# A change to a kernel

A Trainium2 kernel in raw Bass. Each change is traced through the code before it is run; then its result is given, and at the end why.

## The inputs

From the reference program:

~~~python
kernel_name = 'mk_xattn_ffn_d2_seqx_r8_ec6e37'
~~~

The reference program's inputs, by name, type and shape:

~~~text
x: float32 [4, 512, 128]
ctx_1024: float32 [4, 154, 128]
mask_BxS2_if0: int32 [4, 154]
L0_xattn_Wk: float32 [128, 128]
L0_xattn_bk: float32 [128]
L0_xattn_Wv: float32 [128, 128]
L0_xattn_bv: float32 [128]
L0_xattn_Wq: float32 [128, 128]
L0_xattn_bq: float32 [128]
L0_xattn_Woff: float32 [80, 128]
L0_xattn_boff: float32 [80]
L0_xattn_Wo: float32 [128, 128]
L0_xattn_bo: float32 [128]
L0_ffn_gate_w: float32 [32, 128]
L0_ffn_w1: float32 [32, 128, 96]
L0_ffn_w3: float32 [32, 128, 96]
L0_ffn_w2: float32 [32, 96, 128]
L0_ffn_e_bias: float32 [32]
L1_xattn_Wq: float32 [16, 128, 8]
L1_xattn_bq: float32 [16, 8]
L1_xattn_Wk: float32 [16, 128, 8]
L1_xattn_bk: float32 [16, 8]
L1_xattn_Wv: float32 [16, 128, 8]
L1_xattn_bv: float32 [16, 8]
L1_xattn_gamma: float32 [128]
L1_xattn_beta: float32 [128]
L1_ffn_gate_W: float32 [8, 128]
L1_ffn_W_gate: float32 [8, 512, 128]
L1_ffn_W_up: float32 [8, 512, 128]
L1_ffn_W_down: float32 [8, 128, 512]
~~~

## The kernel

This version passes the check below. Parts that the changes do not touch are left out, as marked.

~~~python
import math
from collections import namedtuple
from contextlib import ExitStack
import concourse.bass as bass
from concourse import mybir
F32 = mybir.dt.float32
F32R = mybir.dt.float32r
BF16 = mybir.dt.bfloat16
I32 = mybir.dt.int32
U32 = mybir.dt.uint32
ALU = mybir.AluOpType
ACT = mybir.ActivationFunctionType
AX_X = mybir.AxisListType.X
P = 128
B, S, D = 4, 512, 128
M = 154
H, HD = 16, 8
NK = 5
QT = S // P
GH = 4
NG = H // GH
HK = H * NK
CW = 162
E0, I0, K0 = 32, 96, 4
# ... lines 25 to 27 left out
EPS = 1e-5
EXP_FLOOR = -87.33654
NT = B * QT
TOKENS = B * S
STEPS = NG * NK
ALL_STEPS = B * STEPS
# ... lines 34 to 42 stand in the diff
PT_BANK = (7, 1)
SHIFT_USES = (("xn0", 0), ("xn0", 1), ("xn0", 2), ("xn1", 0), ("xn0", 3), ("xn1", 1), ("xn1", 2))
# ... lines 45 to 52 left out
POST_USES = ("ctxT", "y", "xnT", "lg", "rank")
T0 = K0 * TOKENS // P + E0
REGION = TOKENS + P
XS_ROWS = E0 * REGION + T0 * P
# ... lines 57 to 59 left out
KV_BANKS = (7, 5)
# ... lines 61 to 105 left out
EXPERT_LOADS = 8
# ... lines 107 to 109 left out
TABLE_IN_RANGE = "the tile table is made on the chip: row sums of tile counts bounded by the shapes, and an expert held to the last one"
# ... lines 111 to 115 left out
    def tick(self, ins):
        self.n += 1
        return ins.then_inc(self.sem, 1)
# ... lines 119 to 121 left out
    def link(self, ins):
        self.tick(ins)
        self.settle()
def seq_kernel(nc, a, out):
    ctx = ExitStack()
    with ctx:
        def sb(name, shape, dt=F32, where=ctx):
# ... lines 129 to 131 left out
        PS = ctx.enter_context(nc.psum_tensor("PS", [P, 8, 512], F32))
        index = nc.dram_tensor("index", [2, HK, S], BF16).ap()
# ... lines 134 to 137 left out
        ident = sb("ident", [P, P])
        pcol = sb("pcol", [P, 8 + GH])
# ... lines 140 to 149 left out
        wo = sb("wo", [D, D])
# ... lines 151 to 163 left out
        gw0 = sb("gw0", [D, E0])
        eb0 = sb("eb0", [P, E0])
        gw1 = sb("gw1", [D, E1])
        irow = sb("irow", [P, P])
        irowb = sb("irowb", [P, P], BF16)
        upper = sb("upper", [P, P])
        upperb = sb("upperb", [P, P], BF16)
        onesb = sb("onesb", [P, P], BF16)
        ebase = sb("ebase", [P, E0])
        cx = sb("cx", [D, B, CW])
        XR = sb("XR", [P, NT, D])
        CST = sb("CST", [P, NT, E1])
        xn1 = sb("xn1", [P, 2, QT, D])
        w0all = sb("w0all", [P, NT, K0])
        row0 = sb("row0", [P, NT, K0], I32)
        yrow0 = sb("yrow0", [P, NT, K0], I32)
        rowf = sb("rowf", [P, NT, K0])
        chosen = sb("chosen", [P, NT, K0])
        efill = sb("efill", [P, E0])
        efilli = sb("efilli", [1, E0], I32)
        nil = sb("nil", [P, D])
        def norm(n):
            return Norm(sb("st" + n, [P, QT, 6]), sb("mv" + n, [P, QT, 2]), sb("var" + n, [P, QT]), sb("log" + n, [P, QT]),
                        sb("rstd" + n, [P, QT]), sb("shift" + n, [P, QT]))
        NA, NB, NC = norm("a"), norm("b"), norm("c")
# ... lines 189 to 209 left out
        dxg = ssb("dxg", [P, 2, NG, NK, QT * GH])
        pk = ssb("pk", [P, NK, 2, QT * GH, HD])
        vv = ssb("vv", [P, 3, QT * GH, HD, NK, 2])
        first_tabs = [vv[:, i].rearrange("p q c k s -> p (q c k s)")[:, 0:S] for i in range(2)]
        pkr = ssb("pkr", [P, NK, 2, QT * GH])
        sc = ssb("sc", [P, NK, QT * GH])
        ee = ssb("ee", [P, NK, QT * GH])
        coef = ssb("coef", [P, 2, QT * GH, NK, 2])
        sm = ssb("sm", [P, 3, QT * GH])
        ctok = ssb("ctok", [P, QT, D])
        ctxT = ssb("ctxT", [D, S])
        xn1T = ctxT
        rsc = ssb("rsc", [P, QT, E0])
        rbi = ssb("rbi", [P, QT, E0])
        rmx = ssb("rmx", [P, QT, 8])
        rix = ssb("rix", [P, QT, 8], U32)
        rif = ssb("rif", [P, QT, 8])
        roh = ssb("roh", [P, QT, K0, E0])
        rtmp = ssb("rtmp", [P, QT, K0, E0])
        rmask = ssb("rmask", [P, QT + 1, E0], BF16)
        rsum = ssb("rsum", [P, 2, QT])
        rpos = ssb("rpos", [P, QT, E0])
# ... lines 232 to 234 left out
        Kbd = ksb("Kbd", [P, B, NG, GH, 160], F32R)
# ... lines 236 to 248 left out
            ktmp = sb("ktmp", [P, 2 * B, NG // 2, M], F32, key_ctx)
            khi = sb("khi", [P, 2 * B, NG // 2, M], F32R, key_ctx)
# ... lines 251 to 259 left out
        w0h = psb("w0h", [D, E0 * 2 * I0], F32R)
        with ExitStack() as raw_ctx:
            w0r = sb("w0r", [D, E0 * 2 * I0], F32, raw_ctx)
        w0l = psb("w0l", [D, E0 * 2 * I0], F32R)
# ... lines 264 to 277 left out
        att = asb("att", [P, 2, QT, D])
# ... lines 279 to 335 left out
        names = """consts_in late_in experts0_in consts_made experts0_high experts0_low
            var0 rs0 shifts_ready xn0_ready bias_added tails prep_ps prep_read index_ready index_out tab_f tab_split tab_ready
            t2_ready oh_in0 oh_in1 oh_in2 oh_in3 oh_in4 oh_tail oh_main g_ps g_ev pt_ps pt_used vv_used sc_in sc_exp
# ... lines 339 to 345 stand in the diff
            expert_in experts1_split picked ranked tiles_made lanes_made owners_made tile_table_ps tile_table_made
# ... lines 347 to 362 left out
        def post_use(b, use):
            return len(POST_USES) * b + POST_USES.index(use)
        def piece(n, pieces):
            width = E0 * 2 * I0 // pieces
            return slice(n * width, (n + 1) * width)
        def steps():
            for g in range(ALL_STEPS + STEPS + POST_LAST + 1 - STEPS):
                yield g
# ... lines 371 to 377 stand in the diff
            sp.dma_start(XR[:, 0:QT], a["x"][0:1].rearrange("a (t p) d -> p (a t) d", p=P)).then_inc(s["consts_in"], 16)
            consts = [(ident[:], a["ident"]), (wq0[:], a["wq0"]), (bq0[:], a["bq0"]), (bcol[:], a["bcol"]), (cx[:], a["cx"]),
# ... lines 380 to 423 left out
            def load_tile(i):
                if i % 4 == 0:
                    _, rows4[:] = nc.values_load_multi_w_load_instructions(tabi[0:1, 0, i:i + 4], [mybir.EngineType.SP], min_val=0, max_val=XS_ROWS - P,
                                                                              skip_runtime_bounds_check_because=TABLE_IN_RANGE)
                sp.dma_start(x0[:, i % XB0, :], xs[bass.ds(rows4[i % 4], P)]).then_inc(s["tile_in%d" % (i % XB0 // 2)], 16)
            sp.wait_ge(s["tables_made"], 1)
            for e in range(0, E0 // 2, 4):
                _, rows = nc.values_load_multi_w_load_instructions(efilli[0:1, e:e + 4], [mybir.EngineType.SP], min_val=0, max_val=XS_ROWS - P)
                for row in rows:
                    sp.dma_start(xs[bass.ds(row, P)], nil[:]).then_inc(s["fill_out"], 16)
            sp.wait_ge(s["fill_out"], 16 * (E0 + EXPERT_LOADS))
# ... lines 435 to 441 stand in the diff
            for m in range(XPAIRS, PAIRS):
                sp.wait_ge(s["x0_ps"], m - XPAIRS + 1)
# ... lines 444 to 471 left out
        def _(pool):
# ... lines 473 to 477 left out
            c = Steps(pool, s["pool_step"])
# ... lines 479 to 484 left out
                        pool.tensor_copy(ctail[:, i, :].rearrange("p (r j) -> p r j", j=GH), src).then_inc(s["tails"], 1)
# ... lines 486 to 495 left out
                    pool.tensor_tensor(rows, rows, bo[:].unsqueeze(1).to_broadcast([P, QT, D]), ALU.add).then_inc(s["bias_added"], 1)
# ... lines 497 to 525 left out
                pool.tensor_tensor(w[:, :, 1, :], w[:, :, 0, :], d, ALU.mult).then_inc(s["coef_ready"], 1)
            def weigh_values(q, half, g):
                pool.wait_ge(s["coef_ready"], q + 1)
                pool.wait_ge(s["vv_used"], NK * (q + 1))
                pool.wait_ge(s["oh_main"], min(g + OH_LEAD + 1, ALL_STEPS))
                mine = slice(half * QT * GH // 2, (half + 1) * QT * GH // 2)
                w = coef[:, q % 2, mine].rearrange("p q k s -> p q (k s)").unsqueeze(2).to_broadcast([P, QT * GH // 2, HD, NK * 2])
                v = vv[:, q % 3, mine].rearrange("p q c k s -> p q c (k s)")
# ... lines 534 to 555 stand in the diff
                    prep(b, n)
# ... lines 557 to 567 stand in the diff
            def gather_results(b, n):
                if b:
                    pool.wait_ge(s["x2_ready"], b)
# ... lines 571 to 587 left out
                    pool.tensor_tensor(rows, rows, y[:, :, 0], ALU.add).then_inc(s["x2_ready"], 1)
# ... lines 589 to 643 left out
                    scatter(i - 2)
# ... lines 645 to 654 stand in the diff
                    last = act.activation(to[:, t, :], src[:, t, :], ACT.Identity, bias=nrm.shift[:, t:t + 1], scale=nrm.rstd[:, t:t + 1])
                return last
            def prep(b, n):
                rows = XR[:, b * QT:(b + 1) * QT]
# ... lines 659 to 672 left out
            def keys(i):
                act.wait_ge(s["k_ps"], i + 1)
                for j in range(2):
                    g = 2 * (i % 2) + j
                    src, bias = PS[:, KV_BANKS[i % 2], j * 256:j * 256 + M], bqk1[:, 1, g:g + 1]
# ... lines 678 to 683 stand in the diff
            def post(b, n):
                if n == 9:
                    act.wait_ge(s["post_ps"], post_use(b, "ctxT") + 1)
# ... lines 687 to 695 stand in the diff
                if n == 15:
                    act.wait_ge(s["post_ps"], post_use(b, "xnT") + 1)
                    act.copy(xn1T[:], PS[:, 0, :]).then_inc(s["post_read"], 1)
                if n == 16:
                    act.wait_ge(s["post_ps"], post_use(b, "lg") + 1)
                    act.activation(rsc[:], PS[:, 3, 0:QT * E0].rearrange("p (t e) -> p t e", t=QT), ACT.Exp, scale=-1.0)\
                       .then_inc(s["post_read"], 1)
# ... lines 703 to 711 stand in the diff
                act.wait_ge(s["oh_in%d" % slot], 32 * (g // SLOTS_OH + 1))
                logs.link(act.activation(tail, tail, ACT.Abs, bias=pcol[:, 1:2], scale=-1.0))
                act.activation(tail, tail, ACT.Relu, bias=pcol[:, 6:7], scale=-1.0).then_inc(s["oh_tail"], 1)
# ... lines 715 to 720 left out
            for g in steps():
# ... lines 722 to 740 left out
                preps, posts = parts(g)
# ... lines 742 to 745 left out
                if g >= HIGH_FIRST and (g - HIGH_FIRST) % 3 == 0 and (g - HIGH_FIRST) // 3 < HIGH_PIECES:
# ... lines 747 to 762 stand in the diff
                if m >= 2:
                    act.wait_ge(s["gu_ps"], m - 1)
                act.copy(x0h[:, m % 2, :], PS[:, 0, 0:2 * P]).then_inc(s["x0h_ready"], 1)
# ... lines 766 to 831 left out
            for r in range(FRONT_FIRST, PERIOD * (B - 1) + BACK_LAST + 1):
# ... lines 833 to 836 left out
                for b in range(B):
# ... lines 838 to 840 left out
                    if q == -8:
                        act.wait_ge(s["side_ps"], SIDE["xn2T", b, 0] + 1)
                        act.copy(pnT[:], PS[:, 4, :]).then_inc(s["side_read"], 1)
# ... lines 844 to 850 stand in the diff
                        act.wait_ge(s["side_ps"], SIDE["xn3T", b, 0] + 1)
                        act.copy(xn3T[:], PS[:, 4, :]).then_inc(s["side_read"], 1)
# ... lines 853 to 903 left out
        def _(dve):
# ... lines 905 to 914 left out
            def norm_apply(nrm, src, to, x, n):
                dve.wait_ge(s["rs" + x], n)
                for t in range(QT):
                    last = dve.tensor_scalar(to[:, t, :], src[:, t, :], nrm.mv[:, t, 0:1], nrm.rstd[:, t:t + 1], ALU.subtract, ALU.mult)
                return last
            def norm_shift(nrm, x, n):
                dve.wait_ge(s["rs" + x], n)
                dve.scalar_tensor_tensor(out=nrm.shift[:], in0=nrm.mv[:, :, 0], scalar=-1.0, in1=nrm.rstd[:], op0=ALU.mult, op1=ALU.mult)\
                   .then_inc(s["shifts_ready"], 1)
# ... lines 924 to 994 left out
            def post(b, n):
                rows = XR[:, b * QT:(b + 1) * QT]
                if n == 11:
                    dve.wait_ge(s["post_ps"], post_use(b, "y") + 1)
                    dve.wait_ge(s["bias_added"], b + 1)
# ... lines 1000 to 1016 stand in the diff
                    for t in range(QT):
                        last = dve.max(rmx[:, t, :], rbi[:, t, :])
                    c.link(last)
                if n == 19:
# ... lines 1021 to 1024 left out
                    c.link(dve.tensor_tensor(roh[:], irow[:, 0:E0].unsqueeze(1).unsqueeze(1).to_broadcast([P, QT, K0, E0]),
                                             rif[:, :, 0:K0].unsqueeze(3).to_broadcast([P, QT, K0, E0]), ALU.is_equal))
                if n == 20:
                    with nc.allow_low_precision("sums of zeros and ones, at most one"):
                        dve.reduce_sum(rmask[:, 0:QT, :], roh[:].rearrange("p t k e -> p t e k"), AX_X).then_inc(s["mask_ready"], 1)
                    c.link(dve.tensor_tensor(rtmp[:], roh[:], rsc[:].unsqueeze(2).to_broadcast([P, QT, K0, E0]), ALU.mult))
                if n == 21:
                    w = w0all[:, b * QT:(b + 1) * QT, :]
                    c.link(dve.reduce_sum(w, rtmp[:], AX_X))
                    c.link(dve.reduce_sum(rsum[:, 0, :], w, AX_X))
                    c.link(dve.reciprocal(rsum[:, 1, :], rsum[:, 0, :]))
                    c.tick(dve.tensor_tensor(w, w, rsum[:, 1, :].unsqueeze(2).to_broadcast([P, QT, K0]), ALU.mult))
                if n == 23:
                    dve.wait_ge(s["post_ps"], post_use(b, "rank") + 1)
# ... lines 1039 to 1052 stand in the diff
            def peak(q):
                dve.wait_ge(s["sc_raw"], q + 1)
                dve.reduce_max(sm[:, 0, :], sc[:].rearrange("p k q -> p q k"), AX_X).then_inc(s["peak_ready"], 1)
# ... lines 1056 to 1059 left out
            def combine(q):
                b, g = divmod(q, NG)
                dve.wait_ge(s["vw_ready"], 2 * (q + 1))
                if g == 0 and b:
# ... lines 1064 to 1069 stand in the diff
                slot = g % SLOTS_OH
                dve.wait_ge(s["oh_in%d" % slot], 32 * (g // SLOTS_OH + 1))
                main = oh[:, slot, 0:GH, :]
                dve.tensor_scalar(main, main, pcol[:, 0:1], None, ALU.is_equal).then_inc(s["oh_main"], 1)
            for g in range(OH_LEAD):
                one_hot(g)
            for g in steps():
# ... lines 1077 to 1080 left out
                if 0 <= m < ALL_STEPS:
# ... lines 1082 to 1087 left out
                       .then_inc(s["pt_used"], 1)
# ... lines 1089 to 1108 stand in the diff
            c.link(dve.tensor_tensor(tn[:, 0, :], efill[:], ebase[:], ALU.subtract))
# ... lines 1110 to 1124 left out
            dve.tensor_copy(tabi[:], PS[0:1, 1, 0:2 * P].rearrange("p (v i) -> p v i", v=2)).then_inc(s["tables_made"], 1)
            ids = chosen[:].rearrange("p t k -> p (t k)")
# ... lines 1127 to 1142 stand in the diff
                shape = [P, NT * K0 // 2, E0]
# ... lines 1144 to 1231 left out
            for r in range(FRONT_FIRST, PERIOD * (B - 1) + BACK_LAST + 1):
# ... lines 1233 to 1242 left out
                for b in reversed(range(B)):
# ... lines 1244 to 1255 left out
                    if q == 16 and b == B - 1:
                        y = att[:, b % 2]
                        for t in range(QT):
# ... lines 1259 to 1272 stand in the diff
                        norm_stats(c, NC, rows, "var3")
# ... lines 1274 to 1435 left out
        def _(pe):
# ... lines 1437 to 1483 left out
            def keys(i):
                b, n = divmod(i, 2)
                if i == 0:
                    pe.wait_ge(s["vv_used"], ALL_STEPS)
                if i >= 2:
                    pe.wait_ge(s["k_ev"], i - 1)
                for j in range(2):
                    g = 2 * n + j
                    last = pe.matmul(PS[:, KV_BANKS[i % 2], j * 256:j * 256 + M], wk1[:, g * P:(g + 1) * P], cx[:, b, 1:1 + M],
                                     start=True, stop=True)
                last.then_inc(s["k_ps"], 1)
            def values(b):
                if b >= 2:
                    pe.wait_ge(s["v_ev"], b - 1)
                bank = PS[:, VALUE_BANKS[b % 2], :]
                pe.matmul(bank, cx[:, b, 1:1 + P], wv1[:], start=True, stop=False)
                pe.matmul(bank, vrow[:, 1:1 + P], bv1[:], start=False, stop=True).then_inc(s["v_ps"], 1)
            def post(b, n):
# ... lines 1502 to 1506 left out
                if n == 10:
                    if b == 0:
                        pe.wait_ge(s["late_in"], 16 * N_LATE)
                    pe.wait_ge(s["post_read"], post_use(b, "ctxT") + 1)
# ... lines 1511 to 1518 stand in the diff
                        last = pe.transpose(PS[:, 0, t * P:(t + 1) * P], xn1[:, b % 2, t, :], ident[:])
                    last.then_inc(s["post_ps"], 1)
                if n == 16:
                    pe.wait_ge(s["post_read"], post_use(b, "xnT") + 1)
# ... lines 1523 to 1531 stand in the diff
                        pe.wait_ge(s["consts_made"], 7)
                    pe.matmul(PS[:, 3, P:P + (QT + 1) * E0], upperb[:], rmask[:].rearrange("p t e -> p (t e)"), start=True, stop=False,
                              skip_group_check=True)
                    for t in range(QT):
                        o = PS[:, 3, P + (t + 1) * E0:P + (QT + 1) * E0].rearrange("p (t e) -> p t e", e=E0)
# ... lines 1537 to 1547 stand in the diff
                o = PS[:, 5 + g % 2, :]
                if n == 0:
# ... lines 1550 to 1573 left out
            for g in steps():
# ... lines 1575 to 1578 left out
                preps, posts = parts(g)
                for b, n in preps:
# ... lines 1581 to 1586 stand in the diff
            last.then_inc(s["columns_turned"], 1)
# ... lines 1588 to 1599 left out
                last.then_inc(s["x0_ps"], 1)
# ... lines 1601 to 1607 stand in the diff
            def experts_of(m):
                _, e = nc.values_load_multi_w_load_instructions(tabi[0:1, 1, 2 * m:2 * m + 4], [mybir.EngineType.PE], min_val=0, max_val=E0 - 1,
                                                              skip_runtime_bounds_check_because=TABLE_IN_RANGE)
# ... lines 1611 to 1659 left out
            def maxima(b, j):
                for n, (kind, g, t) in enumerate(MAX_UNITS):
                    if n // 2 - 1 != j:
                        continue
# ... lines 1664 to 1670 stand in the diff
                        pe.wait_ge(s["v_ev"], 2 * B)
# ... lines 1672 to 1852 left out
    a["irow"] = np.tile(np.arange(P, dtype=f), (P, 1))
# ... lines 1854 to 1884 left out
    a["eb0"] = np.tile(w["L0_ffn_e_bias"][None], (P, 1))
# ... lines 1886 to 1911 left out
~~~

## The check

Each version is built for the chip and then run in the instruction-level simulator with its race detector on. The run must end, and the outputs must be finite and agree with the reference within bounds. A version can fail by a data race, a semaphore race, a deadlock, NaN or inf, wrong values, a read of memory that it has not written, or a refusal by the build. The simulator fills memory that was never written with NaN and refuses most reads of bytes that still belong to an earlier tile. The race detector takes semaphore waits and drains, with what follows from them, as order. Queue order serves between TensorE's matmuls and transposes, except in the row-tile case below; on another engine it does not order a compute instruction's write after an earlier compute instruction's read, whatever the distance. It also counts as data races, when nothing orders them, two engines on one PSUM bank and 32-partition quadrant, reads included; two matmuls from different row tiles of one tiling mode into one bank and quadrant; and two Pool instructions in which different Q7 cores both read or both write the same 16 partitions, the cores being counted from each operand's start partition. A wait on an engine's compute instruction covers its earlier compute instructions. Most reads of SBUF or PSUM bytes last written under another tensor's name are refused, padding included.

## Change 1, to the kernel above

~~~diff
--- before.py
+++ after.py
@@ -34,9 +34,12 @@
 PREP_SLOTS = 17
 OH_LEAD = 2
 SCATTER_FIRST = 24
-POST_SLOTS = {11: [9], 12: [10], 13: [11], 14: [13], 15: [14], 16: [15], 17: [16], 18: [17], 19: [19], 20: [20], 21: [21, 22],
-              22: [23]}
-POST_SLOTS.update({SCATTER_FIRST - 1 + n: [SCATTER_FIRST + n] for n in range(16)})
+POST_SLOTS = {11: [9], 12: [10], 13: [11], 14: [13], 15: [14], 16: [15], 17: [16], 18: [17, 19], 19: [20], 20: [22], 21: [23],
+              22: [21]}
+SCATTER_SLOT = 22
+for _n in range(16):
+    POST_SLOTS.setdefault(SCATTER_SLOT + _n, []).append(SCATTER_FIRST + _n)
+HALVES = (slice(0, 2), slice(2, 4))
 POST_LAST = max(POST_SLOTS)
 HIGH_FIRST, HIGH_PIECES, LOW_PIECES = 44, 8, 4
 SLOTS_OH = 5
@@ -339,7 +342,7 @@
             pkr_ready sc_raw peak_ready share_ready coef_ready vw_ready comb_done post_ps post_read var1 rs1 xn1_ready scored mask_ready rows_made
             tables_made fill_out yrows_made table_ready columns_turned tile_in0 tile_in1 tile_in2 tile_in3 tile_in4 tile_in5
             x0_ps x0h_ready x0l_ready gu_ps s0_ready h0_ready hT0_ps hT0_ready y0_ps y0_ready tile_out0 tile_out1 tile_out2
-            zeros_made tailsp k_ps k_ev v_ps v_ev kbd_ready gathered0 gathered1 gathered2 gathered3 gathered4 gathered5 scattered0 scattered1 scattered2 x2_ready xn2_ready side_ps side_read
+            zeros_made k_ps k_ev v_ps v_ev key_sums kbd_ready gathered0 gathered1 gathered2 gathered3 gathered4 gathered5 scattered0 scattered1 scattered2 x2_ready xn2_ready side_ps side_read
             q_made mx_ps mx_used nm_ready s_a s_b s_c e_a e_b e_c ot_ps ot_ev
             att_normed att_scaled beta_added x3_ready var3 rs3 xn3_ready xrows_out
             pool_step dve_step act_step x_sum out_in
@@ -371,7 +374,7 @@
         def parts(g):
             b, n = divmod(g, STEPS)
             preps = [(b + 1, n)] if b + 1 < B and n < PREP_SLOTS else []
-            posts = [(b - d, part) for d in (2, 1) if 0 <= b - d < B for part in POST_SLOTS.get(n + STEPS * (d - 1), ())]
+            posts = [(b - d, part) for d in (2, 1) if 0 <= b - d < B - 1 for part in POST_SLOTS.get(n + STEPS * (d - 1), ())]
             return preps, posts
         @block.sync
         def _(sp):
@@ -435,7 +438,7 @@
             for j in range(2):
                 sp.wait_ge(s["scattered%d" % j], SCATTERED[j])
             sp.wait_ge(s["tables_made"], 2)
-            sp.wait_ge(s["kbd_ready"], 2 * B)
+            sp.wait_ge(s["kbd_ready"], 4 * B)
             rows4 = []
             for i in range(XB0):
                 load_tile(i)
@@ -534,22 +537,22 @@
                 pool.tensor_tensor(v, v, w, ALU.mult).then_inc(s["vw_ready"], 1)
             def scatter_rows(b, n):
                 t, k = divmod(n, K0)
-                pool.wait_ge(s["rows_made"], b + 1)
+                pool.wait_ge(s["rows_made"], b + 1 if b < B - 1 else B + t // 2)
                 pool.indirect_dma_start(xs[:], bass.IndirectOffsetOnAxis(ap=row0[:, QT * b + t, k:k + 1], axis=0),
                                         xn1[:, b % 2, t, :], None).then_inc(s["scattered%d" % (b % 2)], 16)
             for n in FIRST_POOL:
                 prep(0, n)
             for g in steps():
                 q, k = divmod(g - 2, NK)
-                if k == 0 and 1 <= q <= B * NG:
+                if k == 0 and 1 <= q < B * NG:
                     lower_scores(q - 1)
-                if k == 2 and 1 <= q <= B * NG:
+                if k == 2 and 1 <= q < B * NG:
                     weights(q - 1)
-                if k == 3 and 1 <= q <= B * NG:
+                if k == 3 and 1 <= q < B * NG:
                     weigh_values(q - 1, 0, g)
-                if k == 4 and 1 <= q <= B * NG:
+                if k == 4 and 1 <= q < B * NG:
                     weigh_values(q - 1, 1, g)
-                if k == 4 and 0 <= q < B * NG:
+                if k == 4 and 0 <= q < B * NG - 1:
                     raw_scores(q)
                 preps, posts = parts(g)
                 for b, n in preps:
@@ -557,11 +560,13 @@
                 for b, n in posts:
                     if n >= SCATTER_FIRST:
                         scatter_rows(b, n - SCATTER_FIRST)
+            for n in range(QT * K0):
+                scatter_rows(B - 1, n)
             for z in (V2d[:], NMp[:]):
                 pool.memset(z, 0.0).then_inc(s["zeros_made"], 1)
             for b in range(B):
                 pool.tensor_copy(ctailp[:, b].rearrange("p (j r) -> p j r", j=GH),
-                                 cx[:, b, P + 1:P + 33].unsqueeze(1).to_broadcast([D, GH, 32])).then_inc(s["tailsp"], 1)
+                                 cx[:, b, P + 1:P + 33].unsqueeze(1).to_broadcast([D, GH, 32])).then_inc(s["tails"], 1)
             pool.wait_ge(s["yrows_made"], 1)
             for j in range(YB0 // 2):
                 pool.wait_ge(s["tile_out%d" % j], 16 * (PAIRS // YPAIRS))
@@ -645,10 +650,10 @@
         @block.scalar
         def _(act):
             logs = Steps(act, s["act_step"])
-            def deviation(nrm, x, n):
+            def deviation(nrm, x, n, ts=slice(0, QT)):
                 act.wait_ge(s["var" + x], n)
-                logs.link(act.activation(nrm.log[:], nrm.var[:], ACT.Ln))
-                act.activation(nrm.rstd[:], nrm.log[:], ACT.Exp, scale=-0.5).then_inc(s["rs" + x], 1)
+                logs.link(act.activation(nrm.log[:, ts], nrm.var[:, ts], ACT.Ln))
+                act.activation(nrm.rstd[:, ts], nrm.log[:, ts], ACT.Exp, scale=-0.5).then_inc(s["rs" + x], 1)
             def norm_apply(nrm, src, to, b, use):
                 act.wait_ge(s["shifts_ready"], SHIFT_USES.index((use, b)) + 1)
                 for t in range(QT):
@@ -678,6 +683,12 @@
                     act.activation(ktmp[:, i, j, :], src, ACT.Identity, bias=bias)
                     last = act.activation(khi[:, i, j, :], src, ACT.Identity, bias=bias)
                 last.then_inc(s["k_ev"], 1)
+            def spread_bands(i):
+                b, gs_ = i // 2, slice(i % 2 * 2, i % 2 * 2 + 2)
+                act.wait_ge(s["key_sums"], i + 1)
+                for j in range(GH // 2, GH):
+                    last = act.mul(Kbd[:, b, gs_, j, 0:M], ktmp[:, i], pcol[:, 8 + j:9 + j])
+                last.then_inc(s["kbd_ready"], 1)
             def values(b):
                 act.wait_ge(s["v_ps"], b + 1)
                 act.copy(V1[:, b], PS[:, VALUE_BANKS[b % 2], :]).then_inc(s["v_ev"], 1)
@@ -687,9 +698,7 @@
                     act.mul(ctxT[:], PS[:, 0, :], 0.5).then_inc(s["post_read"], 1)
                 if n == 13:
                     deviation(NB, "1", b + 1)
-                    if b == B - 1:
-                        keys(0)
-                if n == 14 and b < B - 1:
+                if n == 14:
                     if b >= 2:
                         act.wait_ge(s["scattered%d" % (b % 2)], 16 * QT * K0 * (b // 2))
                     norm_apply(NB, XR[:, b * QT:(b + 1) * QT], xn1[:, b % 2], b, "xn1").then_inc(s["xn1_ready"], 1)
@@ -703,9 +712,26 @@
                     act.wait_ge(s["post_read"], post_use(b, "lg") + 1)
                     logs.link(act.activation(rsc[:], rsc[:], ACT.Ln, bias=pcol[:, 6:7]))
                     act.activation(rsc[:], rsc[:], ACT.Exp, scale=-1.0).then_inc(s["scored"], 1)
-                    if b == B - 1:
-                        keys(1)
-                        keys(2)
+            def last_post():
+                first = len(POST_USES) * (B - 1)
+                for h, ts in enumerate(HALVES):
+                    cols = slice(ts.start * P, ts.stop * P)
+                    act.wait_ge(s["post_ps"], first + h + 1)
+                    act.mul(ctxT[:, cols], PS[:, 0, cols], 0.5).then_inc(s["post_read"], 1)
+                for h, ts in enumerate(HALVES):
+                    deviation(NB, "1", B + h, ts)
+                for h, ts in enumerate(HALVES):
+                    cols = slice(ts.start * P, ts.stop * P)
+                    act.wait_ge(s["post_ps"], first + 4 + h + 1)
+                    act.copy(xn1T[:, cols], PS[:, 0, cols]).then_inc(s["post_read"], 1)
+                for h, ts in enumerate(HALVES):
+                    act.wait_ge(s["post_ps"], first + 6 + h + 1)
+                    lg = PS[:, 3, ts.start * E0:ts.stop * E0].rearrange("p (t e) -> p t e", e=E0)
+                    logs.link(act.activation(rsc[:, ts], lg, ACT.Exp, scale=-1.0))
+                    logs.link(act.activation(rsc[:, ts], rsc[:, ts], ACT.Ln, bias=pcol[:, 6:7]))
+                    act.activation(rsc[:, ts], rsc[:, ts], ACT.Exp, scale=-1.0).then_inc(s["scored"], 1)
+                for i in range(3):
+                    keys(i)
             def tail_one_hot(g):
                 slot = g % SLOTS_OH
                 tail = oh[:, slot, GH, :]
@@ -747,16 +773,19 @@
                     cols = piece((g - HIGH_FIRST) // 3, HIGH_PIECES)
                     act.wait_ge(s["experts0_in"], 32 * EXPERT_LOADS)
                     act.copy(w0h[:, cols], w0r[:, cols]).then_inc(s["experts0_high"], 1)
+            last_post()
             keys(3)
             act.wait_ge(s["tables_made"], 1)
             for e in range(E0 // 2, E0, 4):
                 _, rows = nc.values_load_multi_w_load_instructions(efilli[0:1, e:e + 4], [mybir.EngineType.Activation], min_val=0,
-                                                                   max_val=XS_ROWS - P)
+                                                                   max_val=XS_ROWS - P, skip_runtime_bounds_check_because=TABLE_IN_RANGE)
                 for row in rows:
                     act.dma_start(xs[bass.ds(row, P)], nil[:]).then_inc(s["fill_out"], 16)
                 i = (e - E0 // 2) // 4 + 4
                 keys(i)
                 values(i - 4)
+            for i in range(2 * B):
+                spread_bands(i)
             act.preload_act_table_set("silu_and_others")
             def high_pair(m):
                 act.wait_ge(s["x0_ps"], m + 1)
@@ -844,7 +873,7 @@
                     if q in Q_SLOTS:
                         query(b, Q_SLOTS[q])
                     if q == 15:
-                        deviation(NB, "1", B + b + 1)
+                        deviation(NB, "1", B + 1 + b + 1)
                     if q == 21:
                         deviation(NC, "3", b + 1)
                     if q == 23:
@@ -1000,17 +1029,8 @@
                     dve.tensor_tensor(rows, rows, PS[:, 2, :].rearrange("p (t d) -> p t d", t=QT), ALU.add).then_inc(s["post_read"], 1)
                     dve.wait_ge(s["post_read"], post_use(b, "y") + 1)
                     norm_stats(c, NB, rows, "var1")
-                if b == B - 1 and n in (10, 15):
-                    dve.wait_ge(s["experts0_high"], HIGH_PIECES)
-                    for i in range(2):
-                        cols = piece((n == 15) * 2 + i, LOW_PIECES)
-                        dve.tensor_tensor(w0l[:, cols], w0r[:, cols], w0h[:, cols].bitcast(F32), ALU.subtract).then_inc(s["experts0_low"], 1)
                 if n == 14:
-                    if b < B - 1:
-                        norm_shift(NB, "1", b + 1)
-                    else:
-                        dve.wait_ge(s["scattered%d" % (b % 2)], 16 * QT * K0 * (b // 2))
-                        norm_apply(NB, rows, xn1[:, b % 2], "1", b + 1).then_inc(s["xn1_ready"], 1)
+                    norm_shift(NB, "1", b + 1)
                 if n == 17:
                     dve.wait_ge(s["scored"], b + 1)
                     c.link(dve.tensor_tensor(rbi[:], rsc[:], eb0[:].unsqueeze(1).to_broadcast([P, QT, E0]), ALU.add))
@@ -1039,14 +1059,80 @@
                     rank = PS[:, 3, P:P + (QT + 1) * E0].rearrange("p (t e) -> p t e", e=E0)
                     c.link(dve.tensor_tensor(rpos[:], rank[:, 0:QT, :], efill[:].unsqueeze(1).to_broadcast([P, QT, E0]), ALU.add))
                     dve.tensor_tensor(efill[:], efill[:], rank[:, QT, :], ALU.add).then_inc(s["post_read"], 1)
-                    if b == B - 1:
-                        dve.wait_ge(s["post_read"], post_use(b, "rank") + 1)
-                        dve.tensor_copy(efilli[:], efill[0:1]).then_inc(s["tables_made"], 1)
                     c.link(dve.tensor_tensor(rtmp[:], roh[:], rpos[:].unsqueeze(2).to_broadcast([P, QT, K0, E0]), ALU.mult))
                     mine = slice(b * QT, (b + 1) * QT)
                     c.link(dve.reduce_sum(rowf[:, mine, :], rtmp[:], AX_X))
                     dve.tensor_copy(row0[:, mine, :], rowf[:, mine, :]).then_inc(s["rows_made"], 1)
                     c.tick(dve.tensor_copy(chosen[:, mine, :], rif[:, :, 0:K0]))
+            def low_weights(i):
+                cols = piece(i, LOW_PIECES)
+                dve.wait_ge(s["experts0_high"], HIGH_PIECES)
+                dve.tensor_tensor(w0l[:, cols], w0r[:, cols], w0h[:, cols].bitcast(F32), ALU.subtract).then_inc(s["experts0_low"], 1)
+            def last_post():
+                b, first = B - 1, len(POST_USES) * (B - 1)
+                rows = XR[:, b * QT:(b + 1) * QT]
+                dve.wait_ge(s["bias_added"], B)
+                for h, ts in enumerate(HALVES):
+                    dve.wait_ge(s["post_ps"], first + 2 + h + 1)
+                    o = PS[:, 2, ts.start * P:ts.stop * P].rearrange("p (t d) -> p t d", d=D)
+                    c.link(dve.tensor_tensor(rows[:, ts], rows[:, ts], o, ALU.add))
+                    for t in range(ts.start, ts.stop):
+                        last = dve.bn_stats(NB.st[:, t, :], rows[:, t, :])
+                    c.link(last)
+                    for t in range(ts.start, ts.stop):
+                        last = dve.bn_aggr(NB.mv[:, t, :], NB.st[:, t, :])
+                    c.link(last)
+                    dve.tensor_scalar(NB.var[:, ts], NB.mv[:, ts, 1], EPS, None, ALU.add).then_inc(s["var1"], 1)
+                dve.wait_ge(s["scattered%d" % (b % 2)], 16 * QT * K0 * (b // 2))
+                for h, ts in enumerate(HALVES):
+                    dve.wait_ge(s["rs1"], B + h)
+                    for t in range(ts.start, ts.stop):
+                        last = dve.tensor_scalar(xn1[:, b % 2, t, :], rows[:, t, :], NB.mv[:, t, 0:1], NB.rstd[:, t:t + 1],
+                                                 ALU.subtract, ALU.mult)
+                    last.then_inc(s["xn1_ready"], 1)
+                low_weights(0)
+                def chosen_experts(h, ts):
+                    shape = [P, 2, K0, E0]
+                    dve.wait_ge(s["scored"], B + h)
+                    c.link(dve.tensor_tensor(rbi[:, ts], rsc[:, ts], eb0[:].unsqueeze(1).to_broadcast([P, 2, E0]), ALU.add))
+                    for t in range(ts.start, ts.stop):
+                        last = dve.max(rmx[:, t, :], rbi[:, t, :])
+                    c.link(last)
+                    for t in range(ts.start, ts.stop):
+                        last = dve.max_index(rix[:, t, :], rmx[:, t, :], rbi[:, t, :])
+                    c.link(last)
+                    c.link(dve.tensor_copy(rif[:, ts], rix[:, ts]))
+                    c.link(dve.tensor_tensor(roh[:, ts], irow[:, 0:E0].unsqueeze(1).unsqueeze(1).to_broadcast(shape),
+                                             rif[:, ts, 0:K0].unsqueeze(3).to_broadcast(shape), ALU.is_equal))
+                def masks(ts):
+                    with nc.allow_low_precision("sums of zeros and ones, at most one"):
+                        dve.reduce_sum(rmask[:, ts, :], roh[:, ts].rearrange("p t k e -> p t e k"), AX_X).then_inc(s["mask_ready"], 1)
+                def rows_of(h, ts):
+                    mine = slice(b * QT + ts.start, b * QT + ts.stop)
+                    dve.wait_ge(s["post_ps"], first + 8 + h + 1)
+                    rank = PS[:, 3, P:P + (QT + 1) * E0].rearrange("p (t e) -> p t e", e=E0)
+                    c.link(dve.tensor_tensor(rpos[:, ts], rank[:, ts, :], efill[:].unsqueeze(1).to_broadcast([P, 2, E0]), ALU.add))
+                    c.link(dve.tensor_tensor(rtmp[:, ts], roh[:, ts], rpos[:, ts].unsqueeze(2).to_broadcast([P, 2, K0, E0]), ALU.mult))
+                    c.link(dve.reduce_sum(rowf[:, mine, :], rtmp[:, ts], AX_X))
+                    dve.tensor_copy(row0[:, mine, :], rowf[:, mine, :]).then_inc(s["rows_made"], 1)
+                    c.tick(dve.tensor_copy(chosen[:, mine, :], rif[:, ts, 0:K0]))
+                    return rank
+                chosen_experts(0, HALVES[0])
+                masks(HALVES[0])
+                chosen_experts(1, HALVES[1])
+                rows_of(0, HALVES[0])
+                masks(HALVES[1])
+                rank = rows_of(1, HALVES[1])
+                c.link(dve.tensor_tensor(efill[:], efill[:], rank[:, QT, :], ALU.add))
+                dve.tensor_copy(efilli[:], efill[0:1]).then_inc(s["tables_made"], 1)
+            def last_shares():
+                b = B - 1
+                w = w0all[:, b * QT:(b + 1) * QT, :]
+                c.link(dve.tensor_tensor(rtmp[:], roh[:], rsc[:].unsqueeze(2).to_broadcast([P, QT, K0, E0]), ALU.mult))
+                c.link(dve.reduce_sum(w, rtmp[:], AX_X))
+                c.link(dve.reduce_sum(rsum[:, 0, :], w, AX_X))
+                c.link(dve.reciprocal(rsum[:, 1, :], rsum[:, 0, :]))
+                c.tick(dve.tensor_tensor(w, w, rsum[:, 1, :].unsqueeze(2).to_broadcast([P, QT, K0]), ALU.mult))
             def products(points):
                 return dve.reduce_sum(pkr[:, points].rearrange("p k s q -> p (k s q)"),
                                       pk[:, points].rearrange("p k s q c -> p (k s q) c"), AX_X)
@@ -1064,6 +1150,35 @@
                     dve.wait_ge(s["post_ps"], post_use(b - 1, "ctxT") + 1)
                 dve.reduce_sum(ctok[:, :, g * GH * HD:(g + 1) * GH * HD],
                                vv[:, q % 3].rearrange("p (t j) c k s -> p t (j c) (k s)", t=QT), AX_X).then_inc(s["comb_done"], 1)
+            LAST = B * NG - 1
+            def last_scores():
+                d = dxg[:, (LAST // NG) % 2, LAST % NG]
+                dve.wait_ge(s["sc_in"], LAST)
+                dve.wait_ge(s["pkr_ready"], LAST + 1)
+                c.link(dve.tensor_tensor(sc[:], pkr[:, :, 1, :], d, ALU.mult))
+                c.link(dve.tensor_tensor(sc[:], sc[:], pkr[:, :, 0, :], ALU.add))
+                c.link(dve.reduce_max(sm[:, 0, :], sc[:].rearrange("p k q -> p q k"), AX_X))
+                dve.tensor_tensor(sc[:], sc[:], sm[:, 0, :].unsqueeze(1).to_broadcast([P, NK, QT * GH]), ALU.subtract)\
+                   .then_inc(s["sc_in"], 1)
+            def last_combine():
+                d = dxg[:, (LAST // NG) % 2, LAST % NG]
+                w = coef[:, LAST % 2].rearrange("p q k s -> p k s q")
+                dve.wait_ge(s["sc_exp"], LAST + 1)
+                c.link(dve.reduce_sum(sm[:, 1, :], ee[:].rearrange("p k q -> p q k"), AX_X))
+                c.link(dve.reciprocal(sm[:, 2, :], sm[:, 1, :]))
+                dve.wait_ge(s["vw_ready"], 2 * (LAST - 1))
+                c.link(dve.tensor_tensor(w[:, :, 0, :], ee[:], sm[:, 2, :].unsqueeze(1).to_broadcast([P, NK, QT * GH]), ALU.mult))
+                c.link(dve.tensor_tensor(w[:, :, 1, :], w[:, :, 0, :], d, ALU.mult))
+                dve.wait_ge(s["vv_used"], ALL_STEPS)
+                g = LAST % NG
+                for ts in HALVES:
+                    mine = slice(ts.start * GH, ts.stop * GH)
+                    w = coef[:, LAST % 2, mine].rearrange("p q k s -> p q (k s)").unsqueeze(2).to_broadcast([P, 2 * GH, HD, NK * 2])
+                    v = vv[:, LAST % 3, mine].rearrange("p q c k s -> p q c (k s)")
+                    c.link(dve.tensor_tensor(v, v, w, ALU.mult))
+                    dve.reduce_sum(ctok[:, ts, g * GH * HD:(g + 1) * GH * HD],
+                                   vv[:, LAST % 3, mine].rearrange("p (t j) c k s -> p t (j c) (k s)", j=GH), AX_X)\
+                       .then_inc(s["comb_done"], 1)
             for n in FIRST_DVE:
                 prep(0, n)
             def one_hot(g):
@@ -1089,20 +1204,23 @@
                     if k == NK - 1:
                         dve.wait_ge(s["pt_used"], m + 1)
                         products(slice(0, NK)).then_inc(s["pkr_ready"], 1)
-                if k == 0 and 1 <= q <= B * NG:
+                if k == 0 and 1 <= q < B * NG:
                     peak(q - 1)
-                if k == 2 and 1 <= q <= B * NG:
+                if k == 2 and 1 <= q < B * NG:
                     share(q - 1)
-                if k == 3 and 2 <= q <= B * NG:
+                if k == 3 and 2 <= q < B * NG:
                     combine(q - 2)
-                if g == ALL_STEPS + 7:
-                    combine(B * NG - 1)
+                if m == ALL_STEPS:
+                    last_scores()
+                    combine(LAST - 1)
+                    last_combine()
                 preps, posts = parts(g)
                 for b, n in preps:
                     for part in DVE_PREPS.get(n, (n,)):
                         prep(b, part)
                 for b, n in posts:
                     post(b, n)
+            last_post()
             ntile, skip, ends = tn[:, 1, :], tn[:, 2, :], tn[:, 3, :]
             c.tick(dve.tensor_tensor(tbelow[:, 0], irow[:, 0:E0].unsqueeze(1).to_broadcast([P, E0, E0]),
                                      irow[:, 0:E0].unsqueeze(2).to_broadcast([P, E0, E0]), ALU.is_le))
@@ -1127,16 +1245,21 @@
             back = rowf[:].rearrange("p t k -> p (t k)")
             c.link(dve.tensor_tensor(ends, ends, ntile, ALU.subtract))
             c.link(dve.scalar_tensor_tensor(out=skip, in0=ends, scalar=-float(P), in1=ebase[:], op0=ALU.mult, op1=ALU.add))
+            last_shares()
+            for i in range(1, LOW_PIECES):
+                low_weights(i)
             c.link(dve.memset(Kb2[:].bitcast(F32), 0.0))
             for i in range(2 * B):
                 b, gs_ = i // 2, slice(i % 2 * 2, i % 2 * 2 + 2)
-                band = lambda cols: pcol[:, 8:8 + GH].unsqueeze(1).unsqueeze(3).to_broadcast([P, 2, GH, cols])
+                band = lambda cols, n: pcol[:, 8:8 + n].unsqueeze(1).unsqueeze(3).to_broadcast([P, 2, n, cols])
                 dve.wait_ge(s["k_ev"], i + 1)
-                c.link(dve.scalar_tensor_tensor(out=ktmp[:, i], in0=khi[:, i].bitcast(F32), scalar=pcol[:, 4:5], in1=ktmp[:, i],
-                                                op0=ALU.mult, op1=ALU.add))
-                dve.tensor_tensor(Kbd[:, b, gs_, :, 0:M], ktmp[:, i].unsqueeze(2).to_broadcast([P, 2, GH, M]), band(M), ALU.mult)
+                dve.scalar_tensor_tensor(out=ktmp[:, i], in0=khi[:, i].bitcast(F32), scalar=pcol[:, 4:5], in1=ktmp[:, i],
+                                         op0=ALU.mult, op1=ALU.add).then_inc(s["key_sums"], 1)
+                dve.wait_ge(s["key_sums"], i + 1)
+                dve.tensor_tensor(Kbd[:, b, gs_, 0:GH // 2, 0:M], ktmp[:, i].unsqueeze(2).to_broadcast([P, 2, GH // 2, M]),
+                                  band(M, GH // 2), ALU.mult)
                 dve.tensor_tensor(Kb2[:, b, gs_, :].rearrange("p g (j m) -> p g j m", j=GH)[:, :, :, 0:M - P],
-                                  ktmp[:, i, :, P:M].unsqueeze(2).to_broadcast([P, 2, GH, M - P]), band(M - P), ALU.mult)\
+                                  ktmp[:, i, :, P:M].unsqueeze(2).to_broadcast([P, 2, GH, M - P]), band(M - P, GH), ALU.mult)\
                    .then_inc(s["kbd_ready"], 1)
             def result_rows(n):
                 part = slice(n % 2 * (NT * K0 // 2), (n % 2 + 1) * (NT * K0 // 2))
@@ -1259,14 +1382,14 @@
                             last = dve.scalar_tensor_tensor(out=y[:, t, :], in0=y[:, t, :], scalar=NB.mv[:, t, 0:1], in1=gamma[:],
                                                             op0=ALU.subtract, op1=ALU.mult)
                         c.link(last)
-                        dve.wait_ge(s["rs1"], B + b + 1)
+                        dve.wait_ge(s["rs1"], B + 1 + b + 1)
                         dve.wait_ge(s["beta_added"], b + 1)
                         for t in range(QT):
                             last = dve.scalar_tensor_tensor(out=rows[:, t, :], in0=y[:, t, :], scalar=NB.rstd[:, t:t + 1],
                                                             in1=rows[:, t, :], op0=ALU.mult, op1=ALU.add)
                         c.link(last)
                     elif q == 16:
-                        norm_apply(NB, att[:, b % 2], att[:, b % 2], "1", B + b + 1).then_inc(s["att_normed"], 1)
+                        norm_apply(NB, att[:, b % 2], att[:, b % 2], "1", B + 1 + b + 1).then_inc(s["att_normed"], 1)
                     if q == 19:
                         if b < B - 1:
                             dve.wait_ge(s["x3_ready"], b + 1)
@@ -1511,8 +1634,6 @@
                     for t in range(QT):
                         last = pe.matmul(PS[:, 2, t * P:(t + 1) * P], ctxT[:, t * P:(t + 1) * P], wo[:], start=True, stop=True)
                     last.then_inc(s["post_ps"], 1)
-                    if b == B - 1:
-                        keys(0)
                 if n == 15:
                     pe.wait_ge(s["xn1_ready"], b + 1)
                     for t in range(QT):
@@ -1523,9 +1644,6 @@
                     for t in range(QT):
                         last = pe.matmul(PS[:, 3, t * E0:(t + 1) * E0], xn1T[:, t * P:(t + 1) * P], gw0[:], start=True, stop=True)
                     last.then_inc(s["post_ps"], 1)
-                    if b == B - 1:
-                        keys(1)
-                        keys(2)
                 if n == 22:
                     pe.wait_ge(s["mask_ready"], b + 1)
                     if b == 0:
@@ -1537,11 +1655,45 @@
                         last = pe.matmul(o, onesb[:], rmask[:, t:t + 1, :].to_broadcast([P, QT - t, E0]), start=False,
                                          stop=(t == QT - 1), skip_group_check=True)
                     last.then_inc(s["post_ps"], 1)
-                    if b == B - 1:
-                        keys(3)
-                        for i in (4, 5):
-                            keys(i)
-                            values(i - 4)
+            def last_post():
+                b, first = B - 1, len(POST_USES) * (B - 1)
+                for h, ts in enumerate(HALVES):
+                    pe.wait_ge(s["comb_done"], NG * B + h)
+                    for t in range(ts.start, ts.stop):
+                        last = pe.transpose(PS[:, 0, t * P:(t + 1) * P], ctok[:, t, :], ident[:])
+                    last.then_inc(s["post_ps"], 1)
+                for h, ts in enumerate(HALVES):
+                    pe.wait_ge(s["post_read"], first + h + 1)
+                    for t in range(ts.start, ts.stop):
+                        last = pe.matmul(PS[:, 2, t * P:(t + 1) * P], ctxT[:, t * P:(t + 1) * P], wo[:], start=True, stop=True)
+                    last.then_inc(s["post_ps"], 1)
+                for h, ts in enumerate(HALVES):
+                    pe.wait_ge(s["xn1_ready"], B + h)
+                    for t in range(ts.start, ts.stop):
+                        last = pe.transpose(PS[:, 0, t * P:(t + 1) * P], xn1[:, b % 2, t, :], ident[:])
+                    last.then_inc(s["post_ps"], 1)
+                for h, ts in enumerate(HALVES):
+                    pe.wait_ge(s["post_read"], first + 2 + h + 1)
+                    for t in range(ts.start, ts.stop):
+                        last = pe.matmul(PS[:, 3, t * E0:(t + 1) * E0], xn1T[:, t * P:(t + 1) * P], gw0[:], start=True, stop=True)
+                    last.then_inc(s["post_ps"], 1)
+                keys(0)
+                keys(1)
+                rank = PS[:, 3, P:P + (QT + 1) * E0].rearrange("p (t e) -> p t e", e=E0)
+                for h, ts in enumerate(HALVES):
+                    pe.wait_ge(s["mask_ready"], B + h)
+                    end = QT + 1 if h else ts.stop
+                    pe.matmul(rank[:, ts.start:end], upperb[:], rmask[:, ts.start:end], start=True, stop=False, skip_group_check=True)
+                    for t in range(ts.stop if h else ts.start + 1):
+                        at = max(t + 1, ts.start)
+                        last = pe.matmul(rank[:, at:end], onesb[:], rmask[:, t:t + 1, :].to_broadcast([P, end - at, E0]), start=False,
+                                         stop=(t == (ts.stop if h else ts.start + 1) - 1), skip_group_check=True)
+                    last.then_inc(s["post_ps"], 1)
+                for i in (2, 3):
+                    keys(i)
+                for i in (4, 5):
+                    keys(i)
+                    values(i - 4)
             def sample(g):
                 b, n = divmod(g, STEPS)
                 slot = g % SLOTS_OH
@@ -1581,6 +1733,7 @@
                     prep(b, n)
                 for b, n in posts:
                     post(b, n)
+            last_post()
             pe.wait_ge(s["table_ready"], 1)
             for v in range(2):
                 last = pe.transpose(PS[0:1, 1, v * P:(v + 1) * P], ttab[:, v:v + 1], ident[:])
@@ -1601,7 +1754,7 @@
             def tail_values(b):
                 bank = PS[:, KV_BANKS[b % 2], :]
                 pe.wait_ge(s["v_ev"], B + max(b - 1, 0))
-                pe.wait_ge(s["tailsp"], b + 1)
+                pe.wait_ge(s["tails"], 2 * B + b + 1)
                 pe.matmul(bank, ctailp[:, b], wv1[:], start=True, stop=False)
                 pe.matmul(bank, vtailp[:], bv1[:], start=False, stop=True).then_inc(s["v_ps"], 1)
             pe.wait_ge(s["k_ev"], 2 * B)
@@ -1664,7 +1817,7 @@
                     u = N_MAX * b + n
                     bank = MAX_BANKS[u % 2]
                     if n == 0:
-                        pe.wait_ge(s["kbd_ready"], 2 * (b + 1))
+                        pe.wait_ge(s["kbd_ready"], 4 * B)
                     if u >= 2:
                         pe.wait_ge(s["mx_used"], u - 1)
                     elif u == 0:
~~~

### Trace

1. The diff, hunk by hunk.
 - `POST_SLOTS` reorders parts: 18 holds 17 and 19, 19 holds 20, 20 holds 22, 21 holds 23, 22 holds 21. Scatters start at slot 22. `HALVES` is new.
 - Semaphores: `tailsp` goes, `key_sums` comes.
 - `parts` keeps batches 0 to 2 only (`b - d < B - 1`).
 - SP waits for `kbd_ready` at `4 * B`.
 - Pool: `scatter_rows` waits on `rows_made` per half for the last batch; query groups stop at 14; 16 scatters follow the loop; the tail copies increment `tails`.
 - ACT: `deviation` takes tile slices; `spread_bands` writes two of four head bands of `Kbd`; `last_post` uses PSUM banks 0 and 3.
 - ACT: a bounds-check flag is added, and the `var1` target rises by one.
 - DVE: `low_weights`, `last_post`, `last_shares`, `last_scores` and `last_combine` are new; `Kbd` work is split with ACT.
 - PE: `last_post` works in halves on banks 0, 2 and 3; keys and values move; the `tails` and `kbd_ready` waits change.

2. `POST_SLOTS` for batches 0 to 2, with STEPS = 20. For b = 2, slot 19 is g = 79, slot 20 is g = 80, slot 21 is g = 81 and slot 22 is g = 82. Part 22 on PE (g = 80) waits for `mask_ready`, which part 20 gives at g = 79. Part 23 (g = 81) waits for the rank matmul. Scatters start at g = 82, after `rows_made`. Those waits are served in order.

3. Does any temporary live across the reordered parts? Part 20 writes `rtmp` as `roh` times `rsc`. Part 21 reads it with `dve.reduce_sum(w, rtmp[:], AX_X)`. Part 23 also writes it: `dve.tensor_tensor(rtmp[:], roh[:], rpos[:]...)`. The old slots ran 20, 21, 23; the new ones run 20, 23, 21. So for b = 0, 1 and 2 part 21 sums row positions where it should sum scores, and `w0all` receives normalised row numbers. The links order everything, so there is no race here. The gate weights are finite and wrong for three quarters of the tokens. That is a certain value fault, visible when outputs are compared.

4. The last query group, LAST = 15. Pool runs groups 0 to 14, giving `sc_in` 15 and `vw_ready` 30. `last_scores` waits for `sc_in` 15 and `pkr_ready` 16. `sc` is free of ACT's earlier read if `share(14)` waits on `sc_exp`; its body is left out. DVE raises `sc_in` to 16 after waiting for 15, so the two incrementing engines are ordered. `combine(14)` waits for `vw_ready` 30, which covers Pool's reads of `sm` and `coef` before `last_combine` writes them.

5. Is ACT's write of `ee` for group 15 ordered after Pool's `weights(14)`? Formerly `lower_scores(15)` followed `weights(14)` on Pool, so its `sc_in` covered the read. Now `sc_in` 16 comes from DVE before `combine(14)`. Any other wait that ACT has lies in left-out lines 722 to 740, so this stays open.

6. `comb_done`: 15 increments from `combine(0)` to `combine(14)`, then two from `last_combine`, reaching 17. PE's `wait_ge(s["comb_done"], NG * B + h)` asks for 16 and 17. The counts agree.

7. PSUM bank 0 in the two `last_post` functions. PE transposes tiles 0 and 1 into columns 0 to 255 and raises `post_ps` to first + 1 = 16. ACT then runs `act.mul(ctxT[:, cols], PS[:, 0, cols], 0.5)` on those columns. PE's next instructions wait only for `comb_done` 17 and write columns 256 to 511 of the same bank, in all four quadrants. What orders ACT's read before that write? `comb_done` 17 follows DVE's second half of `last_combine`, which waits for nothing from ACT's read. The first PE wait on `post_read` comes after both transposes. Nothing orders the pair.

8. Disjoint columns do not help: the Trainium skill's PSUM page says that the collision is per bank and 32-partition quadrant, also at disjoint columns. The check counts it as a data race.

9. Bank 2. PE's half 0 raises `post_ps` to 18 (first is 15), and DVE waits for first + 2 + 0 + 1 = 18 and then reads columns 0 to 255. PE's half 1 waits for `post_read` first + 2, which is ACT's second `ctxT` copy, and writes columns 256 to 511 of bank 2. DVE's read raises nothing that PE waits on here. This is a second unordered pair, and a close one in time, since the half-1 `ctxT` copy may already be done.

10. Bank 0 again. The `xn1` transposes wait for `xn1_ready` B and B + 1. DVE produces both regardless of ACT's `xn1T` copy of the first half, so ACT reads columns 0 to 255 while PE may write 256 to 511. Bank 3 repeats it: ACT's `Exp` reads the first half of the logits while PE's half-1 matmul waits only for `post_read` first + 4.

11. Rank, also bank 3. PE's half 0 waits for `mask_ready` B (4), which depends on the first `scored` only, so ACT's `Exp` over the second logits half has no order with it. By contrast `rows_of(0, ...)` precedes `masks(HALVES[1])` on DVE, so DVE's rank read of half 0 is closed by `mask_ready` 5.

12. Key work. `key_sums` rises once per i, and both ACT and DVE wait for i + 1 before reading `ktmp[:, i]`. ACT writes bands 2 and 3 and DVE bands 0 and 1, which are disjoint. `kbd_ready` gets 8 from each engine, 16 = 4B, and the waits ask for the full total, so mixed increments are harmless.

13. Remaining counts. `rs1` and `var1` end the last batch at B + 1 = 5, and the later targets of B + 1 + b + 1 agree. `rows_made` asks for 4 and 5, given by the two `rows_of`. `experts0_low` still gets four. For `tails`, the count of 2B earlier increments rests on left-out lines.

14. Weighing. Step 3 gives wrong weights on every schedule, but these show only at the final comparison. Steps 7 and 9 to 11 leave ACT or DVE reads and PE writes of one bank and quadrant unordered on every schedule, and the detector meets them during the run. The `ee` question adds a possible race. The forecast is a data race first, with wrong values behind it if the detector let the banks pass.

Verdict before the run: it fails with a data race (chance of passing: 2 in 100).

### Result

The version failed with a data race.

~~~text
RaceCondition: Single-core race (core 0)
WRITE(ee) without proper synchronization with prior op READ(ee) which is Pool instruction #192, but this WRITE is only synchronized with Pool instructions through #190.
Prior Instruction I-1886 :  PL TensorTensor wait:S[vw_ready]>=26 out=[dt.float32@coef_set:[[320, 128], [2, 5], [10, 16]]] in=[dt.float32@ee_set:[[80, 128], [1, 80]], dt.float32@sm_set+32:[[48, 128], [0, 5], [1, 16]]] op=AluOpType.mult  update:S[pool_step]++1
Current Instruction I-3584 : ACT Activation wait:S[sc_in]>=16 out=[dt.float32@ee_set:[[80, 128], [1, 80]]] in=[dt.float32@sc_set:[[80, 128], [1, 80]], 0, 0.17677669529663687, 0] func=ActivationFunctionType.Exp  update:S[sc_exp]++1
~~~

## Trying a fix

Step 5: ACT's `ee` write I-3584 waits for `sc_in` 16, which DVE now raises, so Pool's read I-1886 (#192) in `weights(14)` lies beyond the covered #190. DVE must first see `coef_ready` 15. Steps 3, 7 and 9 to 11 hold too and are mended.

~~~diff
--- before.py
+++ after.py
@@ -725,8 +725,7 @@
                     act.wait_ge(s["post_ps"], first + 4 + h + 1)
                     act.copy(xn1T[:, cols], PS[:, 0, cols]).then_inc(s["post_read"], 1)
+                act.wait_ge(s["post_ps"], first + 8)
+                logs.link(act.activation(rsc[:], PS[:, 3, 0:QT * E0].rearrange("p (t e) -> p t e", t=QT), ACT.Exp, scale=-1.0))
                 for h, ts in enumerate(HALVES):
-                    act.wait_ge(s["post_ps"], first + 6 + h + 1)
-                    lg = PS[:, 3, ts.start * E0:ts.stop * E0].rearrange("p (t e) -> p t e", e=E0)
-                    logs.link(act.activation(rsc[:, ts], lg, ACT.Exp, scale=-1.0))
                     logs.link(act.activation(rsc[:, ts], rsc[:, ts], ACT.Ln, bias=pcol[:, 6:7]))
                     act.activation(rsc[:, ts], rsc[:, ts], ACT.Exp, scale=-1.0).then_inc(s["scored"], 1)
@@ -1048,7 +1047,7 @@
                     with nc.allow_low_precision("sums of zeros and ones, at most one"):
                         dve.reduce_sum(rmask[:, 0:QT, :], roh[:].rearrange("p t k e -> p t e k"), AX_X).then_inc(s["mask_ready"], 1)
-                    c.link(dve.tensor_tensor(rtmp[:], roh[:], rsc[:].unsqueeze(2).to_broadcast([P, QT, K0, E0]), ALU.mult))
                 if n == 21:
                     w = w0all[:, b * QT:(b + 1) * QT, :]
+                    c.link(dve.tensor_tensor(rtmp[:], roh[:], rsc[:].unsqueeze(2).to_broadcast([P, QT, K0, E0]), ALU.mult))
                     c.link(dve.reduce_sum(w, rtmp[:], AX_X))
                     c.link(dve.reduce_sum(rsum[:, 0, :], w, AX_X))
@@ -1159,4 +1158,5 @@
                 c.link(dve.tensor_tensor(sc[:], sc[:], pkr[:, :, 0, :], ALU.add))
                 c.link(dve.reduce_max(sm[:, 0, :], sc[:].rearrange("p k q -> p q k"), AX_X))
+                dve.wait_ge(s["coef_ready"], LAST)
                 dve.tensor_tensor(sc[:], sc[:], sm[:, 0, :].unsqueeze(1).to_broadcast([P, NK, QT * GH]), ALU.subtract)\
                    .then_inc(s["sc_in"], 1)
@@ -1660,4 +1660,6 @@
                 for h, ts in enumerate(HALVES):
                     pe.wait_ge(s["comb_done"], NG * B + h)
+                    if h:
+                        pe.wait_ge(s["post_read"], first + 1)
                     for t in range(ts.start, ts.stop):
                         last = pe.transpose(PS[:, 0, t * P:(t + 1) * P], ctok[:, t, :], ident[:])
@@ -1665,4 +1667,6 @@
                 for h, ts in enumerate(HALVES):
                     pe.wait_ge(s["post_read"], first + h + 1)
+                    if h:
+                        pe.wait_ge(s["var1"], B)
                     for t in range(ts.start, ts.stop):
                         last = pe.matmul(PS[:, 2, t * P:(t + 1) * P], ctxT[:, t * P:(t + 1) * P], wo[:], start=True, stop=True)
@@ -1670,4 +1674,6 @@
                 for h, ts in enumerate(HALVES):
                     pe.wait_ge(s["xn1_ready"], B + h)
+                    if h:
+                        pe.wait_ge(s["post_read"], first + 3)
                     for t in range(ts.start, ts.stop):
                         last = pe.transpose(PS[:, 0, t * P:(t + 1) * P], xn1[:, b % 2, t, :], ident[:])
~~~

`coef_ready` 15 puts Pool's read before DVE's `sc_in` 16. PE's second halves wait for `post_read` 16, `var1` 4 and `post_read` 18. One `Exp` reads bank 3 after both logit halves and before `scored` 4, hence before the rank matmuls. Forming the score product in part 21 keeps `rtmp` intact. None of these waits needs a later PE step. The main risk is a count or reader in left-out lines, such as `tails` or a later `post_read` target. Chance of passing: 72 in 100.

The patched version passed the check.

The pass confirms that the patched version has no fault that the check reports; it was not run on a chip. The `coef_ready` wait cures the `ee` race. It need not stand on DVE: a wait for `coef_ready` 15 on ACT before its write would order the pair too (not run). The bank and `rtmp` edits follow from printed lines, but no run tested any of them alone. Some overlap is given up: PE's second `y` half now waits for DVE's first-half statistics through `var1`, and ACT's logit `Exp` waits for both halves.

## Why change 1 failed

Before the change, Pool itself ran `lower_scores(15)` after `weights(14)`, so the sixteenth `sc_in` came from Pool and covered the earlier read. The deciding rule, that only waits and drains, with what follows from them, give order between engines, is the check's. The Trainium skill's architecture overview calls unsynced concurrent access a real hazard, so a chip could read `ee` overwritten (not run).

The trace in hindsight. The forecast of a data race was right, but the race reported was not the one it rested on: steps 7 to 11 decided it on PSUM banks, while the message names `ee`. Step 5 asked exactly the right question and left it open because ACT's waits lie in left-out lines; the result settles it. Step 14 is too weak in "adds a possible race": that race occurred and was the one reported. Its statement that the detector meets the bank pairs during the run was not borne out, since the run ended on `ee`. The bank pairs of steps 7 and 9 to 11 hold against the printed waits, and so does the `rtmp` fault of step 3, but no run shows them: the patched version mends them together with `ee`, so its pass does not prove them one by one. Step 4's `share(14)` proviso and step 13's `tails` count rested on left-out lines.

To carry over. When an increment moves from one engine to another, check which earlier reads and writes by the first engine it used to cover, and whether some wait, of the new incrementer or of the engine that makes the later access, still orders them before each conflicting access.
